# A change to a kernel

A Trainium2 kernel in raw Bass. Each change is traced through the code before it is run; then its result is given, and at the end why.

## The inputs

From the reference program:

~~~python
kernel_name = 'mk_seq_preln_d1_jaxref_r8_d2fe36'
~~~

The reference program's inputs, by name, type and shape:

~~~text
L0_attn_x: float32 [32, 256, 128]
L0_attn_norm_weight: float32 [128]
L0_attn_w_qkv: float32 [3072, 128]
L0_attn_w_out: float32 [128, 1024]
L0_attn_persist_mem: float32 [16, 4, 64]
L0_ffn_wf: float32 [128, 128]
L0_ffn_uf: float32 [128, 128]
L0_ffn_bf: float32 [128]
L0_ffn_wi: float32 [128, 128]
L0_ffn_ui: float32 [128, 128]
L0_ffn_bi: float32 [128]
L0_ffn_wc: float32 [128, 128]
L0_ffn_uc: float32 [128, 128]
L0_ffn_bc: float32 [128]
L0_ffn_wo: float32 [128, 128]
L0_ffn_uo: float32 [128, 128]
L0_ffn_bo: float32 [128]
L0_ffn_in_c: float32 [128]
~~~

## The kernel

This version passes the check below. Parts that the changes do not touch are left out, as marked.

~~~python
import concourse.bass as bass
from concourse import mybir
from contextlib import ExitStack
NB, NT, D = 32, 256, 128
NH, DH, NPM = 16, 64, 4
DI = NH * DH
P = 128
NPAIR = NH // 2
QT = NT // P
NKEY = NT + NPM
NK2 = NKEY - 2 * P
KPAD = 3 * P
# ... lines 13 to 17 left out
WS = 64.0
# ... lines 19 to 21 left out
GATES = 3
# ... lines 23 to 30 left out
def wait(eng, sem, count):
    if isinstance(count, int) and count <= 0:
        return
    eng.wait_ge(sem, count)
def build(nc, x, x_last, w_qkv_t, w_out_t, norm_w, pm_k, pm_v, ffn_w, ffn_b, bo_row, consts, out):
    f32, f16, bf16 = mybir.dt.float32, mybir.dt.float16, mybir.dt.bfloat16
# ... lines 37 to 41 left out
    with ctx:
        def sb(name, shape, dt):
            return ctx.enter_context(nc.sbuf_tensor(name, shape, dt))
        def sem(name):
            return ctx.enter_context(nc.semaphore(name))
        x_sb = sb("x_sb", [P, NB, QT * D], f32)
# ... lines 48 to 51 left out
        pre = sb("pre", [P, NB, QT * D], f32)
# ... lines 53 to 62 left out
        cos = sb("cos", [P, 2 * NT], f32)
        sin = sb("sin", [P, 2 * NT], f32)
        ident_f = sb("ident_f", [P, P], f32)
        ident_b = sb("ident_b", [P, P], bf16)
        ident_h = sb("ident_h", [P, P], f16)
        mask_q = sb("mask_q", [P, SW0], bf16)
        mask_k2 = sb("mask_k2", [P, NT - Q2], bf16)
        sel_pair = sb("sel_pair", [P, NPAIR, P], f16)
        sel_pm = sb("sel_pm", [96, P], f16)
        pm_parts = sb("pm_parts", [96, DI], f16)
        ones_sum = sb("ones_sum", [P, 4, 32], f32)
        bias_raw = sb("bias_raw", [P, 4], f32)
        bias_half = sb("bias_half", [P, 2], f32)
        nw = sb("nw", [P, 1], f32)
        bo_sb = sb("bo_sb", [1, D], f32)
        bo_one = sb("bo_one", [1, P], f32)
        pmk_raw = sb("pmk_raw", [P, NPAIR * NPM], f32)
# ... lines 80 to 84 left out
        sh_u = sb("sh_u", [P, QT + 1], f32)
        sh_r1 = sb("sh_r1", [P, QT + 1], f32)
        sh_r2 = sb("sh_r2", [P, QT + 1], f32)
        sh_r = sb("sh_r", [P, QT + 1], f32)
        expo = sb("expo", [P, QT + 1], f32)
# ... lines 90 to 97 stand in the diff
        k2 = sb("k2", [P, NH, KPAD], f16)
        v_sb = sb("v_sb", [P, 2, DI], f32)
        v2_sb = sb("v2_sb", [P, DI], f32)
        nmax = sb("nmax", [P, QT, 2, 64], f16)
        prob = sb("prob", [P, 4, 2, SCOL], f32)
        raw = sb("raw", [P, NPAIR, NT], f32)
# ... lines 104 to 110 stand in the diff
        sx_c = sb("sx_c", [P, QT], f32)
        sx_mean = sb("sx_mean", [P, QT], f32)
        sx_r = sb("sx_r", [P, QT], f32)
        xn = sb("xn", [P, QT * D], f32)
        xt_hi = sb("xt_hi", [P, NT], f16)
        xt_lo = sb("xt_lo", [P, NT], f16)
        th = sb("th", [P, GATES, NT], f32)
# ... lines 118 to 120 left out
        c_hi = sb("c_hi", [P, NT], f16)
        c_lo = sb("c_lo", [P, NT], f16)
        cf = sb("cf", [P, QT * D], f32)
        v2_dram = nc.dram_tensor("v2_scratch", [P, DI], f32, kind="Internal").ap()
        bank = [ctx.enter_context(nc.psum_tensor(f"bank{i}", [P, 512], f32)) for i in range(8)]
        ps_proj = [bank[0], bank[1]]
        ps_st = [bank[2], bank[3]]
        ps_sm = bank[4]
        ps_pv = bank[5]
        ps_sum = bank[6]
        ps_misc = bank[7]
        S = {n: sem(n) for n in (
            "ld_x0 ld_x1 ld_x2 ld_x3 ld_w ld_c ld_small ld_wo ld_pm ld_end "
# ... lines 134 to 144 stand in the diff
        ld_x = [S[f"ld_x{i}"] for i in range(nchunk)]
        x_d = x.rearrange("b (q p) d -> p b q d", p=P)
        out_d = out.rearrange("b (q p) d -> p b q d", p=P)
        def at3(t, b):
            return t[:, b, :] if isinstance(b, int) else t[:, bass.ds(b, 1), :].rearrange("p o n -> p (o n)")
        def at3s(t, b, lo, hi):
            return t[:, b, lo:hi] if isinstance(b, int) else t[:, bass.ds(b, 1), lo:hi].rearrange("p o n -> p (o n)")
        def iterations(eng, body):
            for j in (0, 1, 2):
                body(j, True, True, j >= 1, j >= 2)
            with eng.Fori(3, NB - 1) as j:
                body(j, True, True, True, True)
            body(NB - 1, False, True, True, True)
            body(NB, False, False, True, True)
            body(NB + 1, False, False, False, True)
        OWN = (slice(0, 64), slice(64, 128))
        block = ctx.enter_context(nc.Block())
        @block.sync
        def _(sp):
            sp.dma_start(x_end[:, :], x_last).then_inc(S["ld_end"], 16)
            for i in range(nchunk):
                sp.dma_start(x_sb[:, i * xb:(i + 1) * xb, :].rearrange("p b (q d) -> p b q d", q=QT),
                             x_d[:, i * xb:(i + 1) * xb, :, :]).then_inc(ld_x[i], 16)
            sp.dma_start(v_sb[0:NPM, 0, :], pm_v).then_inc(S["ld_pm"], 16)
# ... lines 169 to 187 left out
        def _(pool):
            G = nc.gpsimd
            G.memset(expo[:, :], -0.5).then_inc(S["casts_pool"], 1)
            G.memset(v2_sb[:, :], 0.0).then_inc(S["casts_pool"], 1)
            G.memset(nmax[:, :, :, :], 0.0).then_inc(S["casts_pool"], 1)
            G.memset(k2[:, :, :], 0.0).then_inc(S["casts_pool"], 1)
            G.memset(pm_parts[:, :], 0.0).then_inc(S["casts_pool"], 1)
            G.memset(h_hi[:, 0:NPM], 0.0).then_inc(S["casts_pool"], 1)
            G.memset(h_lo[:, 0:NPM], 0.0).then_inc(S["casts_pool"], 1)
            G.memset(bo_one[:, :], WS).then_inc(S["casts_pool"], 1)
            G.memset(eps[:, :], EPS_LN).then_inc(S["casts_pool"], 1)
            G.memset(eps_rms[:, :], EPS_RMS).then_inc(S["casts_pool"], 1)
            def factors(n, count, base):
# ... lines 201 to 203 left out
                def link(ins):
                    k[0] = k[0] + 1
                    ins.then_inc(S["pool_h"], 1)
                    pool.wait_ge(S["pool_h"], k[0])
                link(G.tensor_tensor(u, v, eps[:, 0:n], ALU.add))
                link(G.tensor_tensor(r1, u, expo[:, 0:n], ALU.pow))
                link(G.tensor_tensor(u, r1, r1, ALU.mult))
                link(G.tensor_tensor(u, u, v, ALU.mult))
                link(G.tensor_tensor(u, u, eps_rms[:, 0:n], ALU.add))
                link(G.tensor_tensor(r2, u, expo[:, 0:n], ALU.pow))
                G.tensor_tensor(sh_r[:, 0:n], r1, r2, ALU.mult).then_inc(S["h_rstd"], 1)
# ... lines 215 to 226 stand in the diff
                        c0 = prob[:, s % 4, :, 0:P]
                        c1 = prob[:, s % 4, :, NT:NT + P]
                        G.affine_select(out=c0, in_=c0, compare_op=ALU.is_ge, fill=0.0, base=NPM,
# ... lines 230 to 247 stand in the diff
            A = nc.scalar
            act.dma_start(w_raw, w_qkv_t).then_inc(S["ld_w"], 16)
            act.dma_start(c_raw, consts).then_inc(S["ld_c"], 16)
            act.dma_start(f_raw, ffn_w).then_inc(S["ld_small"], 16)
            act.dma_start(bias_raw[:, :], ffn_b).then_inc(S["ld_small"], 16)
# ... lines 253 to 256 left out
            A.activation(w_hi[:, :], w_raw, ACT.Copy, scale=WS).then_inc(S["casts_act"], 1)
            act.wait_ge(S["ld_small"], 80)
            fr = f_raw.rearrange("p (g n) -> p g n", g=8)
            A.activation(f_hi[:, 0:4, :], fr[:, 0:4, :], ACT.Copy, scale=WS).then_inc(S["casts_act"], 1)
            A.activation(f_hi[:, 4:8, :], fr[:, 4:8, :], ACT.Copy, scale=WS / 2).then_inc(S["casts_act"], 1)
            A.activation(bias_half[:, :], bias_raw[:, 0:2], ACT.Copy, scale=0.5).then_inc(S["casts_act"], 1)
# ... lines 263 to 265 left out
            A.copy(cos[:, :], const("cos")).then_inc(S["casts_act"], 1)
            A.copy(sin[:, :], const("sin")).then_inc(S["casts_act"], 1)
            A.copy(ident_f[:, :], const("ident")).then_inc(S["casts_act"], 1)
            A.copy(ident_b[:, :], const("ident")).then_inc(S["casts_act"], 1)
            A.copy(mask_q[:, :], const("mask_q")).then_inc(S["casts_act"], 1)
            A.copy(mask_k2[:, :], const("mask_k2")).then_inc(S["casts_act"], 1)
            A.copy(sel_pair[:, :, :].rearrange("p c n -> p (c n)"), const("sel_pair")).then_inc(S["casts_act"], 1)
            A.copy(sel_pm[:, :], const("sel_pm")[0:96, :]).then_inc(S["casts_act"], 1)
            A.copy(ident_h[:, :], const("ident")).then_inc(S["casts_act"], 1)
            A.copy(qk1[:, :, NT:NT + KPAD], const("sel_shift").unsqueeze(2).to_broadcast([P, NH, KPAD])).then_inc(S["casts_act"], 1)
            A.copy(ones_sum[:, :, :].rearrange("p c n -> p (c n)"), const("ones_sum")).then_inc(S["casts_act"], 1)
            def h_high(count, read=0):
                act.wait_ge(S["h_tr"], count)
                wait(act, S["v_ready"], read)
                A.activation(h_hi[:, NPM:NKEY], ps_st[0][:, 0:NT], ACT.Copy, scale=nw[:, :]).then_inc(S["h_hi_done"], 1)
            act.wait_ge(S["end_tr"], 1)
            A.activation(h_end[:, 0, :], ps_sum[:, 0:P], ACT.Copy, scale=nw[:, :]).then_inc(S["end_hi"], 1)
            h_high(1)
            for u in range(2):
                act.wait_ge(S["v2_ready"], u + 1)
                A.activation(raw[:, 2 * u:2 * u + 2, :].rearrange("p c n -> p (c n)"), bank[6 + u][:, :], ACT.Copy,
                             scale=1.0 / WS).then_inc(S["v2_copied"], 1)
            def hi(j, s):
                act.wait_ge(S["rope_sum"], NPAIR * j + s + 1)
                wait(act, S["st_ready"], NH * (j - 1) + 2 * s + 2)
                if isinstance(j, int) and j == 0 and s == 0:
                    act.wait_ge(S["casts_pool"], 4)
# ... lines 293 to 307 stand in the diff
                act.wait_ge(S["st_ready"], NH * bj + h + 1)
                if h % 2 == 0:
                    wait(act, S["sum_ready"], 4 * bj + (s - 4) // 2 + 1)
                A.activation(prob[:, s % 4, h % 2, :], ps_st[h % 2][:, 0:SCOL], ACT.Exp).then_inc(S["exp_done"], 1)
            def raw_copy(bj, s):
                act.wait_ge(S["pv_ready"], NPAIR * bj + s + 1)
                if s == 0:
                    wait(act, S["y_ready"], bj)
                if isinstance(bj, int) and bj == 0 and s == 0:
                    act.wait_ge(S["v2_stored"], 16)
                A.activation(raw[:, s, :], ps_pv[:, 0:NT], ACT.Copy, scale=1.0 / RS).then_inc(S["raw_done"], 1)
            def body(j, h, a, b, c):
                bj, cj = j - 1, j - 2
# ... lines 321 to 363 stand in the diff
            iterations(nc.scalar, body)
            act.wait_ge(S["cf_ready"], 1)
            A.copy(cf[:, :], ps_misc[:, 0:NT]).then_inc(S["cf_done"], 1)
            for g in range(8):
                act.wait_ge(S["fin_sum"], g + 1)
                v = pre[:, 4 * g:4 * g + 4, :]
                A.activation(v, v, ACT.Tanh, scale=1.0 / WS).then_inc(S["fin_tanh"], 1)
        @block.vector
        def _(dve):
            V = nc.vector
            chain = [0]
            def link(ins):
                chain[0] += 1
                ins.then_inc(S["dve_pro"], 1)
                dve.wait_ge(S["dve_pro"], chain[0])
            dve.wait_ge(S["casts_act"], 1)
            V.scalar_tensor_tensor(w_lo[:, :], w_raw, WS, w_hi[:, :], ALU.mult, ALU.subtract).then_inc(S["casts_dve"], 1)
            dve.wait_ge(S["casts_act"], 3)
            fr = f_raw.rearrange("p (g n) -> p g n", g=8)
            V.scalar_tensor_tensor(f_lo[:, 0:4, :], fr[:, 0:4, :], WS, f_hi[:, 0:4, :], ALU.mult,
                                   ALU.subtract).then_inc(S["casts_dve"], 1)
            V.scalar_tensor_tensor(f_lo[:, 4:8, :], fr[:, 4:8, :], WS / 2, f_hi[:, 4:8, :], ALU.mult,
                                   ALU.subtract).then_inc(S["casts_dve"], 1)
# ... lines 387 to 408 left out
            def moments(src, diff, tmp, mean, var, lnk):
                lnk(V.tensor_tensor(diff, src[:, :, 1], src[:, :, 4], ALU.subtract))
                lnk(V.tensor_tensor(mean, src[:, :, 1], src[:, :, 4], ALU.add))
                lnk(V.tensor_tensor(tmp, src[:, :, 2], src[:, :, 5], ALU.add))
                lnk(V.scalar_tensor_tensor(diff, diff, 0.25, diff, ALU.mult, ALU.mult))
                lnk(V.tensor_scalar(mean, mean, 0.5, None, ALU.mult))
                return V.scalar_tensor_tensor(var, tmp, 1.0 / D, diff, ALU.mult, ALU.add)
# ... lines 416 to 418 left out
            def h_low(count):
                dve.wait_ge(S["h_hi_done"], count)
                V.scalar_tensor_tensor(h_lo[:, NPM:NKEY], ps_st[0][:, 0:NT], nw[:, :], h_hi[:, NPM:NKEY],
                                       ALU.mult, ALU.subtract).then_inc(S["h_lo_done"], 1)
# ... lines 423 to 427 left out
            moments(sh[:, :, :], sh_diff[:, :], sh_tmp[:, :], sh_mean[:, :], sh_var[:, :], link).then_inc(S["h_stats"], 1)
            dve.wait_ge(S["h_rstd"], 1)
            normalise(QT, x_end[:, :])
            for q in range(QT):
                last = normalise(q, x_sb[:, 0, q * D:(q + 1) * D])
            last.then_inc(S["h_xn"], 1)
            dve.wait_ge(S["end_hi"], 1)
            V.scalar_tensor_tensor(h_end[:, 1, :], ps_sum[:, 0:P], nw[:, :], h_end[:, 0, :],
                                   ALU.mult, ALU.subtract).then_inc(S["end_done"], 1)
            h_low(1)
            for i in range(1, nchunk):
                dve.wait_ge(ld_x[i], 16)
            def body(j, h, a, b, c):
                bj, cj = j - 1, j - 2
                kh, kb, kc = [0], [0], [0]
                def link_h(ins):
                    kh[0] += 1
                    ins.then_inc(S["dve_h"], 1)
                    dve.wait_ge(S["dve_h"], DVE_H * j + kh[0])
                def link_b(ins):
                    kb[0] += 1
                    ins.then_inc(S["dve_b"], 1)
                    dve.wait_ge(S["dve_b"], DVE_B * bj + kb[0])
                def link_c(ins):
# ... lines 452 to 463 stand in the diff
                    dve.wait_ge(S["sm_ready"], NH * j + h + 1)
                    if h == 0:
                        wait(dve, S["nmax_tr"], j)
                        if isinstance(j, int) and j == 0:
                            dve.wait_ge(S["casts_pool"], 3)
# ... lines 469 to 509 stand in the diff
                        link_c(V.scalar_tensor_tensor(c2[:, :], ga[:, :], 0.5, gb[:, :], ALU.mult, ALU.add))
# ... lines 511 to 549 stand in the diff
            iterations(nc.vector, body)
            dve.wait_ge(S["cf_done"], 1)
            def fin_add(g):
                v = pre[:, 4 * g:4 * g + 4, :]
                V.tensor_tensor(v, v, cf[:, :].unsqueeze(1).to_broadcast([P, 4, QT * D]), ALU.add).then_inc(S["fin_sum"], 1)
            def fin_res(g):
                dve.wait_ge(S["fin_tanh"], g + 1)
# ... lines 557 to 563 stand in the diff
                fin_res(g - 1)
            fin_res(7)
        @block.tensor
        def _(pe):
            T = nc.tensor
            pe.wait_ge(S["casts_act"], 15)
            def transpose_x(j):
                pe.wait_ge(S["h_xn"], j + 1)
                for q in range(QT):
                    last = T.transpose(ps_st[0][:, q * P:(q + 1) * P], xn0[:, q * D:(q + 1) * D], ident_f[:, :])
                last.then_inc(S["h_tr"], 1)
            pe.wait_ge(S["h_xn"], 1)
            T.transpose(ps_sum[:, 0:P], xn0[:, QT * D:(QT + 1) * D], ident_f[:, :]).then_inc(S["end_tr"], 1)
# ... lines 577 to 581 left out
            H, W, FW = (h_hi, h_lo), (w_hi, w_lo), (f_hi, f_lo)
            for u in range(2):
                for i, (p, q) in enumerate(SPLIT):
                    last = T.matmul(bank[6 + u][:, :], h_end[:, p, :], W[q][:, 2 * DI + u * 512:2 * DI + u * 512 + 512],
                                    start=(i == 0), stop=(i == 2))
                last.then_inc(S["v2_ready"], 1)
            pe.wait_ge(S["v2_copied"], 2)
            pe.wait_ge(S["ld_wo"], 16)
            def project(j, s):
# ... lines 591 to 596 left out
                for u in range(2):
                    col = u * DI + s * P
                    for i, (p, q) in enumerate(SPLIT):
                        last = T.matmul(ps_proj[s % 2][:, u * NT:(u + 1) * NT], W[q][:, col:col + P],
                                        H[p][:, NPM:NKEY], start=(i == 0), stop=(i == 2))
                last.then_inc(S["qk_proj"], 1)
            def values(j, ns):
                for n in ns:
                    if n < 2:
                        pe.wait_ge(S["qk_read"], NPAIR * j + 7 + n)
                    else:
                        pe.wait_ge(S["v_done"], 4 * j + n - 1)
                    kc, col = n // 2, 2 * DI + (n % 2) * 512
                    for i, (p, q) in enumerate(SPLIT):
                        last = T.matmul(ps_proj[n % 2][:, :], H[p][:, kc * P:kc * P + P], W[q][:, col:col + 512],
                                        start=(i == 0), stop=(i == 2 and kc == 1))
                    if kc == 0:
                        last = T.matmul(ps_proj[n % 2][:, :], sel_pm[:, :], pm_parts[:, (n % 2) * 512:(n % 2) * 512 + 512],
                                        start=False, stop=True)
                    last.then_inc(S["v_ready"], 1)
            def scores_for_max(j, h):
                s, e = h // 2, h % 2
                if e == 0:
                    pe.wait_ge(S["hi_done"], NPAIR * j + s + 1)
                wait(pe, S["max_done"], NH * j + h)
                for q, c0, n in ((0, 0, SW0), (1, SW0, NKEY)):
                    T.matmul(ps_sm[:, c0:c0 + n], qk1[OWN[e], h, q * P:(q + 1) * P], qk1[OWN[e], h, NT:NT + n],
                             start=True, stop=False)
                    last = T.matmul(ps_sm[:, c0 + n - SW0:c0 + n], ident_b[:, :], mask_q[:, :], start=False, stop=True)
# ... lines 626 to 641 stand in the diff
                ps = ps_st[e]
                for kc, q0, c0 in CHUNKS:
                    o = ps[:, c0:c0 + NT - q0]
                    T.matmul(o, qk1[:, h, NT + kc * P:NT + (kc + 1) * P], qk1[:, h, q0:NT], start=True, stop=False)
                    T.matmul(o, k2[:, h, kc * P:(kc + 1) * P], q2[:, h, q0:NT], start=False, stop=(kc < 2))
                last = T.matmul(o, ident_b[:, :], mask_k2[:, :], start=False, stop=True)
                last.then_inc(S["st_ready"], 1)
            def attend(bj, s):
                pe.wait_ge(S["causal_done"], NPAIR * bj + s + 1)
                wait(pe, S["raw_done"], NPAIR * bj + s)
# ... lines 652 to 657 stand in the diff
                        v = v_sb[:, kc, col:col + DH] if kc < 2 else v2_sb[:, col:col + DH]
                        last = T.matmul(ps_pv[64 * e:64 * e + 64, q0:NT], v, prob[:, s % 4, e, c0:c0 + NT - q0],
# ... lines 660 to 667 stand in the diff
                                        prob[:, (2 * g + r // 2) % 4, r % 2, c0:c0 + NT - q0],
                                        start=(g == 0 and kc == 0), stop=(g == 3 and kc == 2))
                last.then_inc(S["sum_ready"], 1)
            def spread(bj, n):
                if n == 0:
                    pe.wait_ge(S["linv_done"], bj + 1)
                    pe.wait_ge(S["raw_done"], NPAIR * bj + NPAIR)
                if n >= 2:
                    pe.wait_ge(S["norm_done"], 4 * bj + n - 1)
                r = (ps_pv, ps_sum)[n % 2]
                for u in range(2):
                    T.matmul(r[:, u * NT:(u + 1) * NT], sel_pair[:, 2 * n + u, :], linv_hi[:, :], start=True, stop=False)
# ... lines 680 to 687 stand in the diff
                                        start=(s == 0 and q == 0), stop=(s == NPAIR - 1 and q == QT - 1),
                                        skip_group_check=True)
                if n == 3:
                    last.then_inc(S["y_ready"], 1)
            def transpose_xn(cj):
                pe.wait_ge(S["xn_ready"], cj + 1)
                for q in range(QT):
                    last = T.transpose(ps_misc[:, q * P:(q + 1) * P], xn[:, q * D:(q + 1) * D], ident_f[:, :])
                last.then_inc(S["xt_ready"], 1)
            def gates(j, cj, a):
                pe.wait_ge(S["xt_lo_done"], cj + 1)
# ... lines 699 to 709 stand in the diff
                        last = T.matmul(o, FW[q][:, 4 + g, :], C[p][:, :], start=False, stop=(i == 2))
                    if g == 1:
# ... lines 712 to 766 stand in the diff
            for t in range(QT):
                o = ps_misc[:, t * D:(t + 1) * D]
                for i, (p, q) in enumerate(SPLIT):
                    T.matmul(o, C[p][:, t * P:(t + 1) * P], FW[q][:, 7, :], start=(i == 0), stop=False)
                last = T.matmul(o, bo_one[:, :], bo_sb[:, :], start=False, stop=True)
            last.then_inc(S["cf_ready"], 1)
def constants():
# ... lines 774 to 781 left out
    ang = np.repeat(ang, 2, axis=1).T
    sign = np.where(np.arange(DH) % 2 == 0, -1.0, 1.0).astype(np.float32)[:, None]
    both = np.array([DH ** -0.5, 1.0], np.float32) / np.float32(WS)
    put("cos", np.concatenate([np.tile(np.cos(ang), (2, 1)) * f for f in both], axis=1))
    put("sin", np.concatenate([np.tile(np.sin(ang) * sign, (2, 1)) * f for f in both], axis=1))
    put("ident", np.eye(P, dtype=np.float32))
    p = np.arange(P)[:, None]
    put("mask_q", np.where(np.arange(SW0)[None, :] > p + NPM, -1e30, 0.0))
# ... lines 790 to 834 left out
~~~

## The check

Each version is built for the chip and then run in the instruction-level simulator with its race detector on. The run must end, and the outputs must be finite and agree with the reference within bounds. A version can fail by a data race, a semaphore race, a deadlock, NaN or inf, wrong values, a read of memory that it has not written, or a refusal by the build. The simulator fills memory that was never written with NaN and refuses most reads of bytes that still belong to an earlier tile.

## Change 1, to the kernel above

~~~diff
--- before.py
+++ after.py
@@ -90,8 +90,9 @@
         gate_col = sb("gate_col", [P, NPAIR], f32)
         eps = sb("eps", [P, QT + 1], f32)
         eps_rms = sb("eps_rms", [P, QT + 1], f32)
+        x1_col = sb("x1_col", [P, 1], f32)
         xn0 = sb("xn0", [P, (QT + 1) * D], f32)
-        rope_a = sb("rope_a", [P, 2, 2 * NT], f32)
+        rope_a = sb("rope_a", [P, 4, 2 * NT], f32)
         rope_b = sb("rope_b", [P, 2, 2 * NT], f32)
         qk1 = sb("qk1", [P, NH, NT + KPAD], f16)
         q2 = sb("q2", [P, NH, NT], f16)
@@ -104,7 +105,6 @@
         linv = sb("linv", [P, NT], f32)
         linv_hi = sb("linv_hi", [P, NT], f16)
         linv_lo = sb("linv_lo", [P, NT], f16)
-        x1 = sb("x1", [P, QT * D], f32)
         sx = sb("sx", [P, QT, 6], f32)
         sx_a = sb("sx_a", [P, QT], f32)
         sx_b = sb("sx_b", [P, QT], f32)
@@ -134,11 +134,11 @@
             "casts_act casts_dve casts_pool end_tr end_hi end_done v2_ready v2_copied v2_stored "
             "h_stats h_rstd h_xn h_tr h_hi_done h_lo_done "
             "qk_proj qk_read rope_mul rope_sum hi_done hi2_done lo_done sm_ready max_done split_done nmax_tr nmax_copied "
-            "st_ready exp_done causal_done pv_ready raw_done sum_ready linv_done r_ready norm_done y_ready x1_done x1_saved "
+            "st_ready exp_done causal_done pv_ready raw_done sum_ready linv_done r_ready norm_done y_ready x1_done "
             "v_ready v_done v_k2 sx_done sx_rstd xn_ready xt_ready xt_hi_done xt_lo_done gate_ready gate_read state_done "
             "cf_ready cf_done fin_sum fin_tanh fin_out stored "
             "dve_pro dve_h dve_b dve_c pool_h pool_b").split()}
-        DVE_H, DVE_B, DVE_C, POOL_H = 6, 9, 4, 6
+        DVE_H, DVE_B, DVE_C, POOL_H = 6, 3, 10, 6
         SHUF = [i ^ 1 for i in range(32)]
         nchunk = 4
         xb = NB // nchunk
@@ -215,12 +215,14 @@
             pool.wait_ge(S["casts_pool"], 10)
             factors(QT + 1, 1, 0)
             def body(j, h, a, b, c):
-                bj = j - 1
+                bj, cj = j - 1, j - 2
                 for s in range(NPAIR):
-                    slot = s % 2
                     if a:
                         pool.wait_ge(S["qk_read"], NPAIR * j + s + 1)
-                        G.tensor_tensor(rope_b[:, slot, :], rope_b[:, slot, :], sin[:, :], ALU.mult).then_inc(S["rope_mul"], 1)
+                        G.tensor_tensor(rope_b[:, s % 2, :], rope_b[:, s % 2, :], sin[:, :], ALU.mult).then_inc(S["rope_mul"], 1)
+                        pool.wait_ge(S["rope_mul"], NPAIR * j + s + 1)
+                        G.tensor_tensor(rope_a[:, s % 4, :], rope_a[:, s % 4, :], rope_b[:, s % 2, :],
+                                        ALU.add).then_inc(S["rope_sum"], 1)
                     if b:
                         pool.wait_ge(S["exp_done"], NH * bj + 2 * s + 2)
                         G.tensor_tensor(gate_col[:, s:s + 1], expo[:, 0:1], expo[:, 0:1], ALU.mult)
@@ -230,18 +232,13 @@
                                         pattern=[[0, 2], [1, P]], channel_multiplier=-1)
                         G.affine_select(out=c1, in_=c1, compare_op=ALU.is_ge, fill=0.0, base=0,
                                         pattern=[[0, 2], [1, P]], channel_multiplier=-1).then_inc(S["causal_done"], 1)
-                    if a:
-                        pool.wait_ge(S["rope_mul"], NPAIR * j + s + 1)
-                        G.tensor_tensor(rope_a[:, slot, :], rope_a[:, slot, :], rope_b[:, slot, :],
-                                        ALU.add).then_inc(S["rope_sum"], 1)
-                    if h and s == 2:
+                    if h and s == 3:
                         factors(QT, j + 2, POOL_H * (j + 1))
-                if b:
-                    pool.wait_ge(S["sx_done"], bj + 1)
-                    G.tensor_tensor(sx_b[:, :], sx_a[:, :], eps[:, 0:QT], ALU.add).then_inc(S["pool_b"], 1)
-                    pool.wait_ge(S["pool_b"], bj + 1)
-                    G.tensor_tensor(sx_r[:, :], sx_b[:, :], expo[:, 0:QT], ALU.pow).then_inc(S["sx_rstd"], 1)
-                    G.tensor_copy(at3(x_sb, bj), x1[:, :]).then_inc(S["x1_saved"], 1)
+                    if c and s == 2:
+                        pool.wait_ge(S["sx_done"], cj + 1)
+                        G.tensor_tensor(sx_b[:, :], sx_a[:, :], eps[:, 0:QT], ALU.add).then_inc(S["pool_b"], 1)
+                        pool.wait_ge(S["pool_b"], cj + 1)
+                        G.tensor_tensor(sx_r[:, :], sx_b[:, :], expo[:, 0:QT], ALU.pow).then_inc(S["sx_rstd"], 1)
             iterations(nc.gpsimd, body)
         @block.scalar
         def _(act):
@@ -293,15 +290,15 @@
                     act.wait_ge(S["casts_dve"], 5)
                 for e in range(2):
                     h, own, other = 2 * s + e, OWN[e], OWN[1 - e]
-                    qk = rope_a[own, s % 2, :].rearrange("p (u n) -> p u n", u=2)
+                    qk = rope_a[own, s % 4, :].rearrange("p (u n) -> p u n", u=2)
                     o = qk1[own, h, 0:2 * (NT + NPM)].rearrange("p (u n) -> p u n", u=2)[:, :, 0:NT]
                     ins = A.activation(o, qk, ACT.Copy)
                     if e == 1:
                         ins.then_inc(S["hi_done"], 1)
                 for e in range(2):
                     h, own, other = 2 * s + e, OWN[e], OWN[1 - e]
-                    A.activation(k2[own, h, NPM:NKEY], rope_a[own, s % 2, NT:2 * NT], ACT.Copy)
-                    ins = A.activation(q2[other, h, :], rope_a[own, s % 2, 0:NT], ACT.Copy)
+                    A.activation(k2[own, h, NPM:NKEY], rope_a[own, s % 4, NT:2 * NT], ACT.Copy)
+                    ins = A.activation(q2[other, h, :], rope_a[own, s % 4, 0:NT], ACT.Copy)
                 ins.then_inc(S["hi2_done"], 1)
             def exp(bj, h):
                 s = h // 2
@@ -321,43 +318,45 @@
                 for s in range(NPAIR):
                     if b:
                         exp(bj, 2 * s)
+                        exp(bj, 2 * s + 1)
                     if a and s >= 1:
                         hi(j, s - 1)
-                    if b:
-                        exp(bj, 2 * s + 1)
-                    if b and s >= 1:
-                        raw_copy(bj, s - 1)
-                    if c and s == 1:
+                    if c and s == 3:
                         act.wait_ge(S["xt_ready"], cj + 1)
                         wait(act, S["gate_ready"], 2 * cj)
                         A.activation(xt_hi[:, :], ps_misc[:, 0:NT], ACT.Copy).then_inc(S["xt_hi_done"], 1)
-                    if c and s == 3:
+                    if b and s >= 1:
+                        raw_copy(bj, s - 1)
+                    if c and s == 5:
                         act.wait_ge(S["gate_ready"], 2 * cj + 1)
                         wait(act, S["state_done"], cj)
-                        A.activation(th[:, 0, :], ps_proj[0][:, 0:NT], ACT.Tanh, bias=bias_half[:, 0:1],
+                        A.activation(th[:, 0, :], ps_misc[:, 0:NT], ACT.Tanh, bias=bias_half[:, 0:1],
                                      scale=0.5 / WS)
-                        A.activation(th[:, 1, :], ps_proj[0][:, NT:2 * NT], ACT.Tanh, bias=bias_half[:, 1:2],
+                        A.activation(th[:, 1, :], ps_misc[:, NT:2 * NT], ACT.Tanh, bias=bias_half[:, 1:2],
                                      scale=0.5 / WS).then_inc(S["gate_read"], 1)
                         act.wait_ge(S["gate_ready"], 2 * cj + 2)
-                        A.activation(th[:, 2, :], ps_proj[1][:, 0:NT], ACT.Tanh, bias=bias_raw[:, 2:3],
+                        A.activation(th[:, 2, :], ps_proj[0][:, 0:NT], ACT.Tanh, bias=bias_raw[:, 2:3],
                                      scale=1.0 / WS)
-                        A.activation(at3(pre, cj), ps_proj[1][:, NT:2 * NT], ACT.Copy).then_inc(S["gate_read"], 1)
+                        A.activation(at3(pre, cj), ps_proj[0][:, NT:2 * NT], ACT.Copy).then_inc(S["gate_read"], 1)
                 if a:
+                    def value_copy(n):
+                        act.wait_ge(S["v_ready"], 4 * j + n + 1)
+                        if n == 0:
+                            wait(act, S["pv_ready"], NPAIR * j)
+                        A.activation(v_sb[:, n // 2, (n % 2) * 512:(n % 2) * 512 + 512], ps_proj[n % 2][:, :], ACT.Copy,
+                                     scale=1.0 / WS).then_inc(S["v_done"], 1)
                     hi(j, NPAIR - 1)
+                    for n in range(4):
+                        value_copy(n)
+                if h:
+                    h_high(j + 2, 4 * j + 4)
                 if b:
                     raw_copy(bj, NPAIR - 1)
                 if a:
-                    for n in range(4):
-                        act.wait_ge(S["v_ready"], 4 * j + n + 1)
-                        A.activation(v_sb[:, n // 2, (n % 2) * 512:(n % 2) * 512 + 512], ps_proj[n % 2][:, :], ACT.Copy,
-                                     scale=1.0 / WS).then_inc(S["v_done"], 1)
-                if h:
-                    h_high(j + 2, 4 * j + 4)
-                if a:
                     act.wait_ge(S["nmax_tr"], j + 1)
-                    for s0, s1 in ((0, 2), (2, NPAIR)):
+                    for s0, s1 in ((0, 1), (1, NPAIR)):
                         for e in range(2):
-                            m = ps_sum[:, :].bitcast(f16)[OWN[1 - e], 0:NT]
+                            m = ps_misc[:, :].bitcast(f16)[OWN[1 - e], 0:NT]
                             ins = A.activation(qk1[OWN[1 - e], 2 * s0 + e:2 * s1:2, 0:NT],
                                                m.unsqueeze(1).to_broadcast([64, s1 - s0, NT]), ACT.Copy)
                         ins.then_inc(S["nmax_copied"], 1)
@@ -452,12 +451,12 @@
                     kc[0] += 1
                     ins.then_inc(S["dve_c"], 1)
                     dve.wait_ge(S["dve_c"], DVE_C * cj + kc[0])
-                def low(s):
-                    dve.wait_ge(S["hi2_done"], NPAIR * j + s + 1)
+                def low(t, s):
+                    dve.wait_ge(S["hi2_done"], NPAIR * t + s + 1)
                     for e in range(2):
                         h, own, other = 2 * s + e, OWN[e], OWN[1 - e]
-                        V.tensor_tensor(q2[own, h, :], rope_a[own, s % 2, 0:NT], qk1[own, h, 0:NT], ALU.subtract)
-                        ins = V.tensor_tensor(k2[other, h, NPM:NKEY], rope_a[own, s % 2, NT:2 * NT],
+                        V.tensor_tensor(q2[own, h, :], rope_a[own, s % 4, 0:NT], qk1[own, h, 0:NT], ALU.subtract)
+                        ins = V.tensor_tensor(k2[other, h, NPM:NKEY], rope_a[own, s % 4, NT:2 * NT],
                                               k2[own, h, NPM:NKEY], ALU.subtract)
                     ins.then_inc(S["lo_done"], 1)
                 def maxima(h):
@@ -469,41 +468,64 @@
                     V.tensor_reduce(nmax[:, 0, 0, h:h + 1], ps_sm[:, 0:SW0], AX.X, ALU.max, negate=True)
                     V.tensor_reduce(nmax[:, 1, 0, h:h + 1], ps_sm[:, SW0:SW0 + NKEY], AX.X, ALU.max,
                                     negate=True).then_inc(S["max_done"], 1)
+                def divide(n):
+                    dve.wait_ge(S["r_ready"], 4 * cj + n + 1)
+                    if n == 0:
+                        dve.wait_ge(S["raw_done"], NPAIR * cj + NPAIR)
+                    r = (ps_pv, ps_sum)[n % 2]
+                    o = raw[:, 2 * n:2 * n + 2, :].rearrange("p c n -> p (c n)")
+                    V.tensor_tensor(o, r[:, :], o, ALU.mult).then_inc(S["norm_done"], 1)
                 for s in range(NPAIR):
                     if a:
                         dve.wait_ge(S["qk_proj"], NPAIR * j + s + 1)
-                        wait(dve, S["lo_done"], NPAIR * j + s - 1)
-                        V.tensor_tensor(rope_a[:, s % 2, :], ps_proj[s % 2][:, :], cos[:, :], ALU.mult)
+                        wait(dve, S["lo_done"], NPAIR * j + s - 3)
+                        wait(dve, S["rope_sum"], NPAIR * j + s - 1)
+                        V.tensor_tensor(rope_a[:, s % 4, :], ps_proj[s % 2][:, :], cos[:, :], ALU.mult)
                         V.stream_shuffle(rope_b[:, s % 2, :], ps_proj[s % 2][:, :], SHUF).then_inc(S["qk_read"], 1)
                         if s >= 2:
                             maxima(2 * s - 4)
-                        if s >= 1:
-                            low(s - 1)
-                        if s >= 2:
-                            maxima(2 * s - 3)
-                    if h and s == 1:
+                    if c and s <= 1:
+                        divide(2 * s)
+                    if s < 2:
+                        if b:
+                            low(bj, NPAIR - 2 + s)
+                    elif a:
+                        low(j, s - 2)
+                    if c and s <= 1:
+                        divide(2 * s + 1)
+                    if a and s >= 2:
+                        maxima(2 * s - 3)
+                    if c and s == 1:
+                        dve.wait_ge(S["y_ready"], cj + 1)
+                        V.tensor_tensor(at3(x_sb, cj), ps_misc[:, 0:QT * D], at3(x_sb, cj), ALU.add).then_inc(S["x1_done"], 1)
+                        dve.wait_ge(S["x1_done"], cj + 1)
+                        V.tensor_tensor(x1_col[:, 0:1], expo[:, 0:1], expo[:, 0:1], ALU.mult)
+                        V.bn_stats(sx[:, 0, :], at3s(x_sb, cj, 0, D))
+                        link_c(V.bn_stats(sx[:, 1, :], at3s(x_sb, cj, D, 2 * D)))
+                        moments(sx[:, :, :], sx_b[:, :], sx_c[:, :], sx_mean[:, :], sx_a[:, :], link_c).then_inc(S["sx_done"], 1)
+                    if h and s == 2:
                         dve.wait_ge(S["h_xn"], j + 1)
                         V.bn_stats(sh[:, 0, :], at3s(x_sb, j + 1, 0, D))
                         link_h(V.bn_stats(sh[:, 1, :], at3s(x_sb, j + 1, D, 2 * D)))
                         moments(sh[:, 0:QT, :], sh_diff[:, 0:QT], sh_tmp[:, 0:QT], sh_mean[:, 0:QT], sh_var[:, 0:QT],
                                 link_h).then_inc(S["h_stats"], 1)
-                    if h and s == 4:
+                    if h and s == 5:
                         dve.wait_ge(S["h_rstd"], j + 2)
                         dve.wait_ge(S["h_tr"], j + 1)
                         for q in range(QT):
                             last = normalise(q, at3s(x_sb, j + 1, q * D, (q + 1) * D))
                         last.then_inc(S["h_xn"], 1)
-                    if c and s == 0:
+                    if c and s == 2:
                         dve.wait_ge(S["sx_rstd"], cj + 1)
                         wait(dve, S["xt_ready"], cj)
                         for q in range(QT):
-                            last = V.tensor_scalar(xn[:, q * D:(q + 1) * D], x1[:, q * D:(q + 1) * D],
+                            last = V.tensor_scalar(xn[:, q * D:(q + 1) * D], at3s(x_sb, cj, q * D, (q + 1) * D),
                                                    sx_mean[:, q:q + 1], sx_r[:, q:q + 1], ALU.subtract, ALU.mult)
                         last.then_inc(S["xn_ready"], 1)
-                    if c and s == 1:
+                    if c and s == 4:
                         dve.wait_ge(S["xt_hi_done"], cj + 1)
                         V.tensor_tensor(xt_lo[:, :], ps_misc[:, 0:NT], xt_hi[:, :], ALU.subtract).then_inc(S["xt_lo_done"], 1)
-                    if c and s == 4:
+                    if c and s == 6:
                         dve.wait_ge(S["gate_read"], 2 * cj + 2)
                         link_c(V.scalar_tensor_tensor(ga[:, :], th[:, 0, :], 1.0, c2[:, :], ALU.add, ALU.mult))
                         link_c(V.scalar_tensor_tensor(gb[:, :], th[:, 1, :], 1.0, th[:, 2, :], ALU.add, ALU.mult))
@@ -511,39 +533,21 @@
                         link_c(V.tensor_copy(c_hi[:, :], c2[:, :]))
                         V.tensor_tensor(c_lo[:, :], c2[:, :], c_hi[:, :], ALU.subtract).then_inc(S["state_done"], 1)
                 if a:
-                    low(NPAIR - 1)
                     maxima(12)
                     maxima(13)
+                    maxima(14)
+                if h:
+                    h_low(j + 2)
+                if a:
+                    maxima(15)
+                    dve.wait_ge(S["max_done"], NH * j + NH)
+                    V.tensor_copy(nmax[:, :, 1, 0:NH], nmax[:, :, 0, 0:NH]).then_inc(S["split_done"], 1)
                 if b:
                     dve.wait_ge(S["sum_ready"], 4 * bj + 4)
                     link_b(V.reciprocal(linv[:, :], ps_sum[:, 0:NT]))
-                if a:
-                    maxima(14)
-                if b:
                     link_b(V.tensor_scalar(linv[:, :], linv[:, :], RS, None, ALU.mult))
                     link_b(V.tensor_copy(linv_hi[:, :], linv[:, :]))
                     V.tensor_tensor(linv_lo[:, :], linv[:, :], linv_hi[:, :], ALU.subtract).then_inc(S["linv_done"], 1)
-                if a:
-                    maxima(15)
-                if h:
-                    h_low(j + 2)
-                if a:
-                    dve.wait_ge(S["max_done"], NH * j + NH)
-                    V.tensor_copy(nmax[:, :, 1, 0:NH], nmax[:, :, 0, 0:NH]).then_inc(S["split_done"], 1)
-                if b:
-                    dve.wait_ge(S["raw_done"], NPAIR * bj + NPAIR)
-                    for n in range(4):
-                        dve.wait_ge(S["r_ready"], 4 * bj + n + 1)
-                        r = (ps_pv, ps_sum)[n % 2]
-                        o = raw[:, 2 * n:2 * n + 2, :].rearrange("p c n -> p (c n)")
-                        V.tensor_tensor(o, r[:, :], o, ALU.mult).then_inc(S["norm_done"], 1)
-                    dve.wait_ge(S["y_ready"], bj + 1)
-                    wait(dve, S["x1_saved"], bj)
-                    V.tensor_tensor(x1[:, :], ps_misc[:, 0:QT * D], at3(x_sb, bj), ALU.add).then_inc(S["x1_done"], 1)
-                    dve.wait_ge(S["x1_done"], bj + 1)
-                    V.bn_stats(sx[:, 0, :], x1[:, 0:D])
-                    link_b(V.bn_stats(sx[:, 1, :], x1[:, D:2 * D]))
-                    moments(sx[:, :, :], sx_b[:, :], sx_c[:, :], sx_mean[:, :], sx_a[:, :], link_b).then_inc(S["sx_done"], 1)
                 assert not h or kh[0] == DVE_H
                 assert not b or kb[0] == DVE_B
                 assert not c or kc[0] == DVE_C
@@ -557,7 +561,6 @@
                 v = pre[:, 4 * g:4 * g + 4, :]
                 o = x_sb[:, 4 * g:4 * g + 4, :]
                 V.tensor_tensor(o, o, v, ALU.add).then_inc(S["fin_out"], 1)
-            dve.wait_ge(S["x1_saved"], NB)
             fin_add(0)
             for g in range(1, 8):
                 fin_add(g)
@@ -626,16 +629,16 @@
                 last.then_inc(S["sm_ready"], 1)
             def transpose_max(j):
                 pe.wait_ge(S["split_done"], j + 1)
-                wait(pe, S["norm_done"], 4 * j)
-                o = ps_sum[:, :].bitcast(f16)
+                wait(pe, S["gate_read"], 2 * (j - 2) + 1)
+                o = ps_misc[:, :].bitcast(f16)
                 for q in range(QT):
                     last = T.transpose(o[:, q * P:(q + 1) * P], nmax[:, q, :, :].rearrange("p a b -> p (a b)"),
                                        ident_h[:, :])
                 last.then_inc(S["nmax_tr"], 1)
             def scores_t(bj, h):
                 s, e = h // 2, h % 2
-                if h in (0, 4):
-                    pe.wait_ge(S["nmax_copied"], 2 * bj + 1 + h // 4)
+                if h in (0, 2):
+                    pe.wait_ge(S["nmax_copied"], 2 * bj + 1 + h // 2)
                 if e == 0:
                     pe.wait_ge(S["lo_done"], NPAIR * bj + s + 1)
                 wait(pe, S["exp_done"], NH * bj + h - 1)
@@ -652,6 +655,7 @@
                 if s == 0:
                     pe.wait_ge(S["v_done"], 4 * bj + 4)
                     pe.wait_ge(S["v_k2"], 16 * bj + 16)
+                    wait(pe, S["norm_done"], 4 * bj)
                 for kc, q0, c0 in CHUNKS:
                     for e in range(2):
                         col = (2 * s + e) * DH
@@ -660,8 +664,6 @@
                                         start=(kc == 0), stop=(kc == 2))
                 last.then_inc(S["pv_ready"], 1)
             def sums(bj, g):
-                if g == 0:
-                    pe.wait_ge(S["nmax_copied"], 2 * bj + 2)
                 for kc, q0, c0 in CHUNKS:
                     for r in range(4):
                         last = T.matmul(ps_sum[32 * r:32 * r + 32, q0:NT], ones_sum[:, g, :],
@@ -680,8 +682,10 @@
                     last = T.matmul(r[:, u * NT:(u + 1) * NT], sel_pair[:, 2 * n + u, :], linv_lo[:, :],
                                     start=False, stop=True)
                 last.then_inc(S["r_ready"], 1)
-            def project_out(bj, n):
+            def project_out(bj, n, a):
                 pe.wait_ge(S["norm_done"], 4 * bj + n + 1)
+                if n == 0 and a:
+                    pe.wait_ge(S["nmax_copied"], 2 * (bj + 2))
                 for s in (2 * n, 2 * n + 1):
                     for q in range(QT):
                         last = T.matmul(ps_misc[:, q * D:(q + 1) * D], raw[:, s, q * P:(q + 1) * P], wo_sb[:, s, :],
@@ -699,11 +703,9 @@
                 wait(pe, S["state_done"], cj)
                 X, C = (xt_hi, xt_lo), (c_hi, c_lo)
                 if a:
-                    pe.wait_ge(S["qk_read"], NPAIR * j + 3)
+                    pe.wait_ge(S["qk_read"], NPAIR * j + 5)
                 for g in range(GATES):
-                    if g == 2 and a:
-                        pe.wait_ge(S["qk_read"], NPAIR * j + 4)
-                    o = ps_proj[g // 2][:, (g % 2) * NT:(g % 2) * NT + NT]
+                    o = (ps_misc, ps_proj[0])[g // 2][:, (g % 2) * NT:(g % 2) * NT + NT]
                     for i, (p, q) in enumerate(SPLIT):
                         T.matmul(o, FW[q][:, g, :], X[p][:, :], start=(i == 0), stop=False)
                     for i, (p, q) in enumerate(SPLIT):
@@ -712,55 +714,62 @@
                         last.then_inc(S["gate_ready"], 1)
                 for t in range(QT):
                     for i, (p, q) in enumerate(SPLIT):
-                        last = T.matmul(ps_proj[1][:, NT + t * D:NT + (t + 1) * D], X[p][:, t * P:(t + 1) * P],
+                        last = T.matmul(ps_proj[0][:, NT + t * D:NT + (t + 1) * D], X[p][:, t * P:(t + 1) * P],
                                         FW[q][:, 3, :], start=(i == 0), stop=(i == 2))
                 last.then_inc(S["gate_ready"], 1)
             def body(j, h, a, b, c):
                 bj, cj = j - 1, j - 2
                 for s in range(NPAIR):
                     if a:
-                        if c and s in (4, 5):
-                            pe.wait_ge(S["gate_read"], 2 * cj + s - 3)
+                        if c and s == 6:
+                            pe.wait_ge(S["gate_read"], 2 * cj + 2)
                         project(j, s)
                         if s >= 2:
                             scores_for_max(j, 2 * s - 4)
+                    if c and s == 1:
+                        project_out(cj, 1, a)
+                        spread(cj, 3)
                     if b:
                         scores_t(bj, 2 * s)
                         scores_t(bj, 2 * s + 1)
-                        if s >= 1:
-                            attend(bj, s - 1)
+                    if c and s == 0:
+                        spread(cj, 0)
+                        spread(cj, 1)
+                        project_out(cj, 0, a)
+                        spread(cj, 2)
+                    if c and s == 1:
+                        project_out(cj, 2, a)
+                        project_out(cj, 3, a)
+                    if b and s >= 1:
+                        attend(bj, s - 1)
                         if s in (2, 4, 6):
                             sums(bj, s // 2 - 1)
                     if a and s >= 2:
                         scores_for_max(j, 2 * s - 3)
-                    if c and s == 1:
+                    if c and s == 3:
                         transpose_xn(cj)
-                    if c and s == 3:
+                    if c and s == 5:
                         gates(j, cj, a)
-                if b:
-                    attend(bj, NPAIR - 1)
-                    sums(bj, 3)
                 if a:
                     scores_for_max(j, 12)
                     values(j, (0,))
+                    scores_for_max(j, 13)
+                    values(j, (1,))
+                if b:
+                    attend(bj, NPAIR - 1)
+                if a:
+                    values(j, (2,))
+                if b:
+                    sums(bj, 3)
+                if a:
+                    scores_for_max(j, 14)
+                    values(j, (3,))
                 if h:
                     wait(pe, S["exp_done"], NH * bj + NH - 1)
                     transpose_x(j + 1)
                 if a:
-                    scores_for_max(j, 13)
-                    values(j, (1, 2))
-                    scores_for_max(j, 14)
-                    values(j, (3,))
                     scores_for_max(j, 15)
-                if b:
-                    for n in range(4):
-                        spread(bj, n)
-                        if n >= 1:
-                            project_out(bj, n - 1)
-                if a:
                     transpose_max(j)
-                if b:
-                    project_out(bj, 3)
             iterations(nc.tensor, body)
             pe.wait_ge(S["state_done"], NB)
             C = (c_hi, c_lo)
~~~

### Trace

1. Hunks in order.
 - Buffers: `rope_a` gets 4 slots, `x1_col` is added, `x1` is dropped.
 - Semaphores: `x1_saved` goes; `DVE_B` is 3 and `DVE_C` is 10.
 - Pool: the rope add follows the multiply directly; `sx_r` moves to `c and s == 2` with cj; the x1 copy goes.
 - ACT: `hi` indexes `s % 4`; both exps lead; xt copy at s=3, gates at s=5 read from `ps_misc` and `ps_proj[0]`; `value_copy` moves; the nmax copy reads `ps_misc`, split (0,1),(1,8).
 - DVE: `low(t, s)` lags by two; `divide`, the residual add and sx move into body j for cj; xn comes from `x_sb`; the tail is reordered; the `x1_saved` wait goes.
 - PE: `transpose_max` writes `ps_misc`; `scores_t` waits at h in (0, 2); `attend` gains a `norm_done` wait; `sums` loses its `nmax_copied` wait; `project_out` gains `a`; gates change bank; spread and project_out move to s=0,1 of the next body.

2. `rope_a` and `rope_b`. The write at s waits `lo_done >= 8j+s-3`, which is low of s-4.
 - In body j-1 lows 0..5 ran, giving 8j-2. At s=0 the need is 8j-3, at s=1 8j-2. At s=2 it is 8j-1, given by `low(bj, 6)` at s=0; at s=7 it is 8j+4, given by low(j,3) at s=5.
 - `low` follows `hi2_done`, so ACT's reads of the slot are over too. `rope_b[s % 2]` waits `rope_sum >= 8j+s-1`, the add of s-2. Both hold.

3. Link counts. `link_b` is called 3 times. `link_c` is called once after `bn_stats`, 5 times in `moments` and 4 times for ga, gb, c2 and c_hi, which is 10 if the hidden context lines hold no other. Both match.

4. Is there a cycle around s=0..2 of a middle body, j=5 (bj=4, cj=3)?
 - PE: project(5,0), scores_t(4,0), scores_t(4,1), spread(3,0), spread(3,1). `linv_done >= 4` came at the end of DVE's body 4 and `raw_done >= 32` from ACT's body 4.
 - project_out(3,0) needs `norm_done >= 13`, which is `divide(0)` in DVE s=0, after `qk_proj >= 41`, already issued. `divide(1)` follows low(4,6), whose `hi2_done` is from body 4.
 - PE s=1 then needs `divide(2)`, behind `qk_proj >= 42` from project(5,1), also earlier. ACT's raw_copy(4,0) needs `y_ready >= 4`, given by project_out(3,3) before attend(4,0). No cycle there.

5. Later in the body.
 - Pool's sx at s=2 needs only DVE's s=1; DVE's xn at s=2 needs Pool's affine of s=2, fed by exps 4 and 5, which PE issues before its own s=3.
 - PE s=6 waits `gate_read >= 2cj+2`. ACT gives that at s=5 before `raw_copy(bj, 4)`, and the gates precede the wait on PE.
 - In the tail, `h_low` precedes maxima(15) on DVE, while PE transposes x before scores 15, needing only maxima(13). `value_copy(0)` needs `pv_ready >= 8j`, and attend(bj,7) stands before values(2). This runs through.

6. `ps_sum` and `ps_pv`. spread(cj,1) overwrites the sums only after `linv_done`, issued after the reciprocal's link. sums(bj,0) at s=2 follows PE's wait `norm_done >= 4cj+4` in project_out(cj,3). attend(bj,0) repeats that bound as `4 * bj`. Dropping the `nmax_copied` wait in `sums` is harmless, since nmax no longer lives in that bank.

7. `x_sb` in place of `x1`. The add writes `x_sb[cj]`, and `x1_done` is waited before `bn_stats` reads it. sx_b is used by DVE, then by Pool after `sx_done`, and DVE returns only past `sx_rstd`. `x1_col` is written and not read in the printed lines, from `expo`, which Pool set first. This closes.

8. `ps_misc` is now shared by nmax, y, the xn transposes and gates 0 and 1. Is each handover ordered?
 - y to xn: DVE's read precedes `xn_ready`. xn to gates: `xt_lo_done`. gates to nmax: `gate_read >= 2*(j-2)+1`.
 - nmax to y: `if n == 0 and a: pe.wait_ge(S["nmax_copied"], 2 * (bj + 2))`. With bj = cj = j-2 the value is 2j, both copies of body j-1. For j=5 it is 10. Correct while `a` holds.

9. The guard makes the wait vanish when a is False. `iterations` calls `body(NB, False, False, True, True)` and then `body(NB + 1, False, False, False, True)`.
 - At j=33 no nmax copy of the preceding body exists and the value would be 66, over the final 64, so skipping is right there. The ACT gate reads of body 32 precede raw_copy(31,7), whose `raw_done >= 256` spread(31,0) waits for.
 - At j=32 the preceding body, j=31, did run `transpose_max(31)`, and ACT copies `ps_misc` into `qk1` with two increments, 63 and 64. The wait needed is 64, and it is skipped.

10. Does another wait cover j=32? PE's order after `transpose_max(31)`, with `a` False:
 - scores_t(31,0): h=0 gives `nmax_copied >= 2*31+1 = 63`, so only the first copy, pair 0, is known complete. It also waits `lo_done >= 249` and `exp_done >= 495`.
 - scores_t(31,1): `exp_done >= 496`, the last exp of batch 30, from body 31 and before the copies.
 - spread(30,0): `linv_done >= 31`, from DVE's tail of body 31, which waits on no nmax copy; `raw_done >= 248`, which ACT issues before the copies. spread(30,1) adds none.
 - project_out(30,0): `norm_done >= 121`. This is `divide(0)`, the first DVE work of body 32, behind only `r_ready >= 121` and `raw_done >= 248`.
 - The wait for 64 comes with scores_t(31,2), at s=1, after this project_out.

11. What meets there? ACT's second pair of copies reads `ps_misc[:, :].bitcast(f16)[OWN[1 - e], 0:NT]`, 512 bytes per partition. project_out writes `ps_misc[:, q * D:(q + 1) * D]` over all 128 partitions, columns 0..255 fp32, covering those bytes.
 - Each of those two copies handles 7 × 256 = 1792 elements, about 1.5 µs or more at one element per cycle, after the increment to 63. PE meanwhile has two score groups, eight spread matmuls and one DVE divide, so overlap in time is plausible as well as unordered.
 - The Trainium skill says a TensorE write and a ScalarE read on one bank and quadrant are not arbitrated and raise a collision. The engines run independent streams with only semaphores between them, so nothing printed orders this pair.

12. Remaining places. Gate 2 and the pre columns enter `ps_proj[0]` after `qk_read >= 8j+5`, the read of s=4, and project(j,6) waits for both gate reads. For j=32, `v_done >= 4*31+4` in attend(31,0) frees that bank earlier. `qk1`'s other half is rewritten only after hi(j,7) waited `st_ready >= 16j`. `h_low`'s read of `ps_st[0]` precedes `split_done` on DVE, hence `nmax_copied` and scores_t. All hold.

13. Weighing: no cycle or wrong count was found in the printed lines. The one fault is in body 32, where project_out(30,0) overwrites `ps_misc` while ACT's second nmax copy may still read it, because the `and a` guard drops the wait for 64. A happens-before detector should report it whatever the timing; wrong values for the last batch would be only a consequence. The forecast is a data race on that PSUM bank.

Verdict before the run: it fails with a data race (chance of passing: 6 in 100).

### Result

The version failed with a data race.

~~~text
PsumBankConflict: PSUM bank conflict (core 0): PE WRITE(bank7) and the earlier Activation READ(bank7) both use PSUM bank 7, partitions 0-31, and nothing orders them: the earlier instruction is Activation instruction #2743 and engine PE is only synchronized with Activation instructions through #2741.
Prior Instruction I-1386 : ACT Activation out=[dt.float16@qk1_set+1920:[[10240, 64], [1280, 7], [1, 256]]] in=[dt.float16@bank7_set:[[1024, 64], [0, 7], [1, 256]], 0, 1, 0] func=ActivationFunctionType.Copy  update:S[nmax_copied]++1
Current Instruction I-5010 :  PE Matmult wait:S[norm_done]>=121 out=[dt.float32@bank7_set:[[512, 128], [1, 128]]] in=[dt.float32@wo_sb_set:[[1024, 128], [1, 128]], dt.float32@raw_set:[[2048, 128], [1, 128]]] start_tensor_calc=True stop_tensor_calc=False tile_size=(128, 128) tile_position=(0, 0) 
~~~

## Trying a fix

Steps 9 to 11 found this fault. The PE write I-5010, waiting `norm_done` >= 121, is project_out(30, 0); I-1386 reads bank7 for pairs 1 to 7. Passing `b` restores the wait for 64 at j=32 and still skips 66 at j=33.

~~~diff
--- before.py
+++ after.py
@@ -736,5 +736,5 @@
                         spread(cj, 0)
                         spread(cj, 1)
-                        project_out(cj, 0, a)
+                        project_out(cj, 0, b)
                         spread(cj, 2)
                     if c and s == 1:
~~~

At j=32 `b` holds and PE waits for `nmax_copied` 64, the second increment of body 31, which needs nothing from body 32, so no cycle arises. From j=2 to 31 both flags are True. At j=33 the unreachable 66 is skipped, and `raw_done` >= 256 covers the gate reads. The remaining risk is a fault hidden in the last two bodies or the closing section, or a value bound missed; neither shows in the printed lines. Chance of passing: 90 in 100.

The patched version passed the check.

The run confirms that PE's first y write in body 32 is now ordered after the second copy group; the patched version was not run on a chip. The patch cures the fault and adds no wait in another body. It gives up the unordered overlap of that write with those copies. The parameter is still named `a` and the other three calls still pass `a`, which only `n == 0` would use.

## Why change 1 failed

The PSUM page of the Trainium skill decides the case: a TensorE write and a ScalarE read of one bank and quadrant are not arbitrated and raise a collision. A chip is exposed whenever they overlap (not run). Before the change nmax lived in `ps_sum`, and `sums` waited for `2 * bj + 2` before overwriting it, in every body with a batch to attend, body 32 included.

The trace in hindsight. The forecast was right, with the right pair. Steps 9 and 10 decided it: `a` False at j=32, threshold 64 against the 63 actually waited for.

Step 5 is false where it says "ACT gives that at s=5 before `raw_copy(bj, 4)`". In the new ACT body `raw_copy(bj, s - 1)` stands before `if c and s == 5:`, so the gate reads follow it. No cycle results: attend(bj,4) precedes the gates on PE. Step 5 also has PE issue exps 4 and 5. ACT issues them; PE issues the scores that feed them, before its own s=3, so that argument stands.

The result settles that nothing orders the pair. It does not settle whether wrong values would follow. The patched version's pass fits the trace's finding of no cycle, and it bears out the link counts that step 3 left resting on hidden lines. The runs named no second fault.

To carry over. When a PSUM bank or another buffer gets a new tenant and the wait guarding the handover sits under a pipeline-stage flag, evaluate that flag in each drain body: unless another wait orders the pair, it must follow whether the earlier body issued the access, not whether the current one issues its next.
